# First version of a raw-Bass kernel for rotation folding, capacity-limited MoE routing and an eight-expert FFN with scatter-add

A Trainium2 kernel in raw Bass, reviewed for correctness before it was run.

## The reference

~~~python
import numpy as np
import jax
import jax.numpy as jnp
def _softmax(x, axis=-1):
    return jax.nn.softmax(x, axis=axis)
def _gelu(x):
    return jax.nn.gelu(x, approximate=True)
def _silu(x):
    return jax.nn.silu(x)
def _sigmoid(x):
    return jax.nn.sigmoid(x)
def _layernorm(x, axis=-1, eps=1e-05):
    m = jnp.mean(x, axis=axis, keepdims=True)
    v = jnp.var(x, axis=axis, keepdims=True)
    return (x - m) / jnp.sqrt(v + eps)
def _scatter_add(tgt, idx, src, axis=0):
    return tgt.at[idx].add(src)
def _segment_sum(src, seg, n):
    return jax.ops.segment_sum(src, seg, n)
kernel_name = 'mk_adaln_ffn_d1_seqx_r2_4e4282'
def setup_inputs(seed: int=0):
    np.random.seed(seed)
    _w = jnp.asarray
    def _rec_inputs():
        import jax
        import jax.numpy as jnp
        _rk = jax.random.key(seed)
        x = -0.0003929 + 0.9999 * jax.random.normal(jax.random.fold_in(_rk, 1), (8, 512, 512), jnp.float32)
        _lenS = 512 - jax.random.randint(jax.random.fold_in(_rk, 7), (8,), 0, max(1, 512 // 4) + 1, jnp.int32)
        _lenS2 = 512 - jax.random.randint(jax.random.fold_in(_rk, 8), (8,), 0, max(1, 512 // 4) + 1, jnp.int32)
        cond_256 = -0.0209273 + 1.04763 * jax.random.normal(jax.random.fold_in(_rk, 11), (8, 128), jnp.float32)
        return (x, cond_256)
    x, cond_256 = _rec_inputs()
    def _L0_cond_setup():
        import jax, jax.numpy as jnp
        import numpy as np
        EPS = 1e-08
        def hamilton(q1, q2):
            w1, x1, y1, z1 = (q1[..., i, :] for i in range(4))
            w2, x2, y2, z2 = (q2[..., i, :] for i in range(4))
            w = w1 * w2 - x1 * x2 - y1 * y2 - z1 * z2
            x = w1 * x2 + x1 * w2 + y1 * z2 - z1 * y2
            y = w1 * y2 - x1 * z2 + y1 * w2 + z1 * x2
            z = w1 * z2 + x1 * y2 - y1 * x2 + z1 * w2
            return jnp.stack([w, x, y, z], axis=-2)
        def _normalize(q):
            return q / jnp.sqrt(jnp.sum(q * q, axis=0, keepdims=True) + EPS)
        key = jax.random.key(seed)
        k1, k2, k3, k4 = jax.random.split(key, 4)
        B, T, d_model = (4, 2048, 512)
        quat_dim = d_model // 4
        x = jax.random.normal(k1, (B, T, d_model), dtype=jnp.float32)
        q_left = jax.random.normal(k2, (4, quat_dim), dtype=jnp.float32)
        q_right = jax.random.normal(k3, (4, quat_dim), dtype=jnp.float32)
        spectral_gate = jax.random.uniform(k4, (1, 1, 1, quat_dim), dtype=jnp.float32)
        return {'x': x, 'q_left': q_left, 'q_right': q_right, 'spectral_gate': spectral_gate}
    _L0_cond_all = _L0_cond_setup()
    _L0_cond_in = {k: v for k, v in _L0_cond_all.items() if k in ('q_right', 'spectral_gate')}
    del _L0_cond_all
    def _L0_ffn_setup():
        import math
        import jax, jax.numpy as jnp
        import numpy as np
        D_MODEL = 512
        NUM_EXPERTS = 8
        D_FF_EXPERT = max(64, int(D_MODEL * 4 * 0.25))
        THRESHOLD = 0.9
        CAP_FACTOR = 1.0
        INIT_STD = 0.02
        def _xmoe_route(probs):
            N, E = probs.shape
            order = jnp.argsort(-probs, axis=-1)
            p_sorted = jnp.take_along_axis(probs, order, axis=-1)
            csum = jnp.cumsum(p_sorted, axis=-1)
            reached = (csum >= THRESHOLD).at[:, -1].set(True)
            k_idx = jnp.argmax(reached, axis=-1)
            select_prefix = jnp.arange(E)[None, :] <= k_idx[:, None]
            rows = jnp.arange(N)[:, None]
            assign_mask = jnp.zeros((N, E), dtype=bool).at[rows, order].set(select_prefix)
            rank = jnp.arange(1, E + 1, dtype=probs.dtype)[None, :]
            R_sorted = jnp.where(select_prefix, p_sorted - rank, jnp.full_like(p_sorted, -1000000000.0))
            R = jnp.zeros((N, E), dtype=probs.dtype).at[rows, order].set(R_sorted)
            capacity = int(math.ceil(N / E) * CAP_FACTOR)
            C = min(capacity, N)
            tok_order = jnp.argsort(-R, axis=0)
            topC = tok_order[:C, :]
            keep = jnp.zeros((N, E), dtype=bool).at[topC, jnp.arange(E)[None, :]].set(True)
            final_mask = assign_mask & keep
            return jnp.where(final_mask, probs, jnp.zeros_like(probs))
        key = jax.random.key(seed)
        k_x, k_g, k_w1, k_w2 = jax.random.split(key, 4)
        B, T = (4, 1024)
        x = jax.random.normal(k_x, (B, T, D_MODEL), dtype=jnp.float32)
        bound = 1.0 / math.sqrt(D_MODEL)
        gate_w = jax.random.uniform(k_g, (NUM_EXPERTS, D_MODEL), minval=-bound, maxval=bound, dtype=jnp.float32)
        w1 = INIT_STD * jax.random.normal(k_w1, (NUM_EXPERTS, D_FF_EXPERT, D_MODEL), dtype=jnp.float32)
        w2 = INIT_STD * jax.random.normal(k_w2, (NUM_EXPERTS, D_MODEL, D_FF_EXPERT), dtype=jnp.float32)
        return {'x': x, 'gate_w': gate_w, 'w1': w1, 'w2': w2}
    _L0_ffn_all = _L0_ffn_setup()
    _L0_ffn_in = {k: v for k, v in _L0_ffn_all.items() if k in ('gate_w', 'w1', 'w2')}
    del _L0_ffn_all
    return {'x': x, 'cond_256': cond_256, 'L0_cond_q_right': _L0_cond_in['q_right'], 'L0_cond_spectral_gate': _L0_cond_in['spectral_gate'], 'L0_ffn_gate_w': _L0_ffn_in['gate_w'], 'L0_ffn_w1': _L0_ffn_in['w1'], 'L0_ffn_w2': _L0_ffn_in['w2']}
def reference(x, cond_256, L0_cond_q_right, L0_cond_spectral_gate, L0_ffn_gate_w, L0_ffn_w1, L0_ffn_w2):
    import jax
    import jax.numpy as jnp
    def _L0_cond_ref(x, q_left, q_right, spectral_gate):
        import jax, jax.numpy as jnp
        import numpy as np
        EPS = 1e-08
        def hamilton(q1, q2):
            w1, x1, y1, z1 = (q1[..., i, :] for i in range(4))
            w2, x2, y2, z2 = (q2[..., i, :] for i in range(4))
            w = w1 * w2 - x1 * x2 - y1 * y2 - z1 * z2
            x = w1 * x2 + x1 * w2 + y1 * z2 - z1 * y2
            y = w1 * y2 - x1 * z2 + y1 * w2 + z1 * x2
            z = w1 * z2 + x1 * y2 - y1 * x2 + z1 * w2
            return jnp.stack([w, x, y, z], axis=-2)
        def _normalize(q):
            return q / jnp.sqrt(jnp.sum(q * q, axis=0, keepdims=True) + EPS)
        B, T, d_model = x.shape
        quat_dim = d_model // 4
        x_quat = x.reshape(B, T, 4, quat_dim)
        x_spectral = jnp.fft.fft(x_quat, axis=1)
        x_filtered = jnp.fft.ifft(x_spectral * spectral_gate, axis=1).real.astype(x.dtype)
        q_left_n = _normalize(q_left)
        q_right_n = _normalize(q_right)
        conj_sign = jnp.array([1.0, -1.0, -1.0, -1.0], dtype=x.dtype)[:, None]
        q_right_conj = q_right_n * conj_sign
        x_right = hamilton(x_filtered, q_right_conj)
        x_rotated = hamilton(q_left_n, x_right)
        return x_rotated.reshape(B, T, d_model)
    def _L0_ffn_ref(x, gate_w, w1, w2):
        import math
        import jax, jax.numpy as jnp
        import numpy as np
        D_MODEL = 512
        NUM_EXPERTS = 8
        D_FF_EXPERT = max(64, int(D_MODEL * 4 * 0.25))
        THRESHOLD = 0.9
        CAP_FACTOR = 1.0
        INIT_STD = 0.02
        def _xmoe_route(probs):
            N, E = probs.shape
            order = jnp.argsort(-probs, axis=-1)
            p_sorted = jnp.take_along_axis(probs, order, axis=-1)
            csum = jnp.cumsum(p_sorted, axis=-1)
            reached = (csum >= THRESHOLD).at[:, -1].set(True)
            k_idx = jnp.argmax(reached, axis=-1)
            select_prefix = jnp.arange(E)[None, :] <= k_idx[:, None]
            rows = jnp.arange(N)[:, None]
            assign_mask = jnp.zeros((N, E), dtype=bool).at[rows, order].set(select_prefix)
            rank = jnp.arange(1, E + 1, dtype=probs.dtype)[None, :]
            R_sorted = jnp.where(select_prefix, p_sorted - rank, jnp.full_like(p_sorted, -1000000000.0))
            R = jnp.zeros((N, E), dtype=probs.dtype).at[rows, order].set(R_sorted)
            capacity = int(math.ceil(N / E) * CAP_FACTOR)
            C = min(capacity, N)
            tok_order = jnp.argsort(-R, axis=0)
            topC = tok_order[:C, :]
            keep = jnp.zeros((N, E), dtype=bool).at[topC, jnp.arange(E)[None, :]].set(True)
            final_mask = assign_mask & keep
            return jnp.where(final_mask, probs, jnp.zeros_like(probs))
        B, T, D = x.shape
        N = B * T
        xf = x.reshape(N, D)
        probs = jax.nn.softmax(xf @ gate_w.T, axis=-1)
        scores_sel = _xmoe_route(probs)
        h = jax.nn.gelu(jnp.einsum('nd,efd->enf', xf, w1), approximate=False)
        y_e = jnp.einsum('enf,edf->end', h, w2)
        y = jnp.einsum('ne,end->nd', scores_sel, y_e)
        return y.reshape(B, T, D)
    x = x + _L0_ffn_ref(_L0_cond_ref(x, cond_256, L0_cond_q_right, L0_cond_spectral_gate), L0_ffn_gate_w, L0_ffn_w1, L0_ffn_w2)
    return x
_drawn_inputs = setup_inputs
def setup_inputs(seed=0):
    import zlib
    import numpy as np
    out = dict(_drawn_inputs(seed))
    spreads = {}
    factors = {'cond_256': 7.649,
     'L0_cond_q_right': 7.571,
     'L0_cond_spectral_gate': 8.0,
     'L0_ffn_gate_w': 8.0,
     'L0_ffn_w1': 7.603,
     'L0_ffn_w2': 7.558}
    for name, (base, spread) in spreads.items():
        noise = np.random.default_rng([zlib.crc32(name.encode()), seed]).standard_normal(out[name].shape)
        drawn = base * np.exp(spread * noise) if base else spread * noise
        out[name] = jnp.asarray(drawn.astype(out[name].dtype))
    for name, factor in factors.items():
        out[name] = (out[name] * factor).astype(out[name].dtype)
    return out
~~~

## The kernel

A first version; none has passed the check yet.

The kernel folds the spectral gate and both quaternion rotations into the gate and first-layer weights, so the experts can work on gathered rows of the original x. It computes the softmax, ranks the experts per token, and finds each expert's capacity threshold with an eight-round, eight-way search shared by VectorE and ScalarE. One-hot matmuls then turn positions into gather and scatter tables. Each expert runs as float32r products split into high and low parts, and its scaled rows are scatter-added onto a copy of x, with all five engines ordered by hand-written semaphores.

~~~python
import numpy as np
from contextlib import ExitStack
import concourse.bass as bass
from concourse import mybir
FP32 = mybir.dt.float32
F32R = mybir.dt.float32r
FP16 = mybir.dt.float16
U32 = mybir.dt.uint32
I32 = mybir.dt.int32
ALU = mybir.AluOpType
ACT = mybir.ActivationFunctionType
AX = mybir.AxisListType
P = 128
B, T_SEQ, D = 8, 512, 512
N = B * T_SEQ
NT = N // P
E, F = 8, 512
CAP = N // E
C4 = D // P
F4 = F // P
S4 = CAP // P
TG = 512
NG = N // TG
XRING = 4
KV, KA = 4, 3
KT = KV + KA
ROUNDS = 8
TC = P // E
KEY_MID = 0.5
NA, NB = 32, 16
SPARE = CAP
NEPS = 1e-8
THRESHOLD = 0.9
KEY_ULP = 2.0 ** -24
FILLED = -6144.0
EMPTY = 8192.0
CF, NCF = {}, 0
for _name, _width in (("ident", P), ("sel", E), ("octet", NA), ("spare", S4), ("start", KT), ("need", KT),
                      ("step", ROUNDS * KT), ("offset", ROUNDS * KT)):
    CF[_name] = (NCF, NCF + _width)
    NCF += _width
CH = dict(tok=(0, NT), iota=(NT, NT + NA), spread=(NT + NA, NT + NA + P), ones=(NT + NA + P, NT + NA + 2 * P),
          chunks=(NT + NA + 2 * P, NT + NA + 3 * P), lower=(NT + NA + 3 * P, NT + NA + 4 * P))
NCH = CH["lower"][1]
NQ = 8 + 4 + 1 + C4 * E
SA = [[1, -1, -1, -1], [1, 1, -1, 1], [1, 1, 1, -1], [1, -1, 1, 1]]
SB = [[1, 1, 1, 1], [-1, 1, -1, 1], [-1, 1, 1, -1], [-1, -1, 1, 1]]
def build(nc, xt_d, x_d, small_d, w1_d, w2_d, cf_d, ch_d, out_d):
    probs_d = nc.dram_tensor("probs_scratch", (N * E, 1), FP32, kind="Internal").ap()
    ctx = ExitStack()
    with ctx:
        ctx.enter_context(nc.allow_low_precision(reason="counts up to 256 are exact in float16"))
        def sb(name, shape, dt=FP32):
            return ctx.enter_context(nc.sbuf_tensor(name, shape, dt))
        def sem(name):
            return ctx.enter_context(nc.semaphore(name))
        cf = sb("cf", [P, NCF])
        ch = sb("ch", [P, NCH], FP16)
        small = sb("small", [P, NQ])
        cfv = lambda k: cf[:, CF[k][0]:CF[k][1]]
        chv = lambda k: ch[:, CH[k][0]:CH[k][1]]
        sq = sb("sq", [P, 12])
        nrm = sb("nrm", [P, 8])
        qn = sb("qn", [P, 8])
        rotA = sb("rotA", [P, 4, 4])
        rotB = sb("rotB", [P, 4, 4])
        rot = sb("rot", [P, 4, 4])
        rtmp = sb("rtmp", [P, 4, 4])
        gfold = sb("gfold", [P, C4, E])
        gtmp = sb("gtmp", [P, C4, E])
        region = sb("region", [P, XRING * C4 * TG])
        xt = region[:, :].rearrange("p (r c n) -> p r c n", r=XRING, c=C4)
        before = region[:, 0:NT * E * E].rearrange("p (t e f) -> p t e f", e=E, f=E)
        mass = region[:, NT * E * E:2 * NT * E * E].rearrange("p (t e f) -> p t e f", e=E, f=E)
        lev = sb("lev", [P, E, NT * E], FP16)
        tk = lambda name: sb(name, [P, NT, E])
        cent, prob, rank, csum, arank, key = (tk(n) for n in ("cent", "prob", "rank", "csum", "arank", "key"))
        rmax = sb("rmax", [P, NT])
        rsum = sb("rsum", [P, NT])
        lowlev = sb("lowlev", [P, E, E])
        rstar = sb("rstar", [P, E])
        keys = sb("keys", [P, N // TC])
        hits = region[:, 0:KT * N // TC // 2].bitcast(FP16).rearrange("p (k n) -> p k n", k=KT)
        base = sb("base", [P, 2, KT])
        thr = sb("thr", [P, 2, KT])
        nxt = sb("nxt", [P, KT])
        cnt = sb("cnt", [P, 2, KT], FP16)
        passed = sb("passed", [P, KT])
        best = sb("best", [P, 1])
        tb = sb("tb", [P, E])
        mask = sb("mask", [P, 2, E, NT], FP16)
        seg = sb("seg", [P, 2 * E * NT])
        places = region[:, N // 2:N].rearrange("p (q e t) -> p q e t", e=E, t=NT)
        incl, pos, posi, pab = places[:, 0:2], places[:, 2:4], places[:, 4].bitcast(I32), places[:, 5:7].bitcast(I32)
        ab = sb("ab", [P, 2, E, NT], FP16)
        hotA = sb("hotA", [P, NT, NA], FP16)
        hotB = sb("hotB", [P, NT, 2 * NB], FP16)
        tabU = sb("tabU", [2 * NB, NA], FP16)
        tabV = sb("tabV", [P, NA])
        tabf = sb("tabf", [P, S4])
        scat = sb("scat", [P, E, S4], U32)
        gath = sb("gath", [P, E, S4], U32)
        pidx = sb("pidx", [P, E, S4], U32)
        ptmp = sb("ptmp", [P, 2, S4], U32)
        w1raw = sb("w1raw", [P, 2, C4, F])
        w2raw = sb("w2raw", [P, F4, D])
        w1rot = sb("w1rot", [P, C4, F])
        w1h = [sb(f"w1h{i}", [P, C4, F], F32R) for i in range(2)]
        w1l = [sb(f"w1l{i}", [P, C4, F], F32R) for i in range(2)]
        w2h = [sb(f"w2h{i}", [P, F4, D], F32R) for i in range(2)]
        w2l = [sb(f"w2l{i}", [P, F4, D], F32R) for i in range(2)]
        xg = sb("xg", [P, S4, D])
        xh = sb("xh", [P, C4, CAP], F32R)
        xl = sb("xl", [P, C4, CAP], F32R)
        hf = sb("hf", [P, 2, CAP])
        hh = sb("hh", [P, F4, CAP], F32R)
        hl = sb("hl", [P, F4, CAP], F32R)
        score = sb("score", [P, 2, S4])
        ysb = sb("ysb", [P, S4, D])
        bank = [ctx.enter_context(nc.psum_tensor(f"bank{i}", [P, 512], FP32)) for i in range(8)]
        xbank, hbank, ybank = bank[0:2], bank[2:4], bank[4:6]
        ubank, vbank = bank[6], bank[7]
        small_in, cf_in, ch_in = sem("small_in"), sem("cf_in"), sem("ch_in")
        xt_in = [sem(f"xt_in{i}") for i in range(XRING)]
        w1_in = [sem(f"w1_in{i}") for i in range(2)]
        w2_in = sem("w2_in")
        out_base, probs_out = sem("out_base"), sem("probs_out")
        squares, roots = sem("squares"), sem("roots")
        gate_folded, logits_mm = sem("gate_folded"), sem("logits_mm")
        dve_step = sem("dve_step")
        centred, exped, prob_ready = sem("centred"), sem("exped"), sem("prob_ready")
        lev_ready, lev_mm = sem("lev_ready"), sem("lev_mm")
        key_ready, key_mm = sem("key_ready"), sem("key_mm")
        thr_ready, cnt_v, cnt_a, cnt_mm = sem("thr_ready"), sem("cnt_v"), sem("cnt_a"), sem("cnt_mm")
        base_ready, tb_mm = sem("base_ready"), sem("tb_mm")
        mask_ready, prefix_mm = sem("mask_ready"), sem("prefix_mm")
        hot_ready, u_mm, u_ev, v_mm, slots_ready = (sem(n) for n in ("hot_ready", "u_mm", "u_ev", "v_mm", "slots_ready"))
        xg_in = sem("xg_in")
        score_in = [sem(f"score_in{i}") for i in range(2)]
        xt_mm, x_hi, x_lo = sem("xt_mm"), sem("x_hi"), sem("x_lo")
        w1_rot, w1_hi, w1_lo = sem("w1_rot"), sem("w1_hi"), sem("w1_lo")
        w2_hi, w2_lo = sem("w2_hi"), sem("w2_lo")
        h_mm, h_act, h_hi, h_lo = sem("h_mm"), sem("h_act"), sem("h_hi"), sem("h_lo")
        y_mm, y_ev = sem("y_mm"), sem("y_ev")
        added = [sem(f"added{i}") for i in range(S4)]
        block = ctx.enter_context(nc.Block())
        @block.sync
        def _(sp):
            sp.dma_start(small[:, :], small_d).then_inc(small_in, 16)
            def load_x(g):
                if g >= XRING:
                    sp.wait_ge(logits_mm, g - XRING + 1)
                sp.dma_start(xt[:, g % XRING], xt_d[g]).then_inc(xt_in[g % XRING], 16)
            def load_w1(e):
                if e >= 2:
                    sp.wait_ge(w1_rot, C4 * (e - 1))
                sp.dma_start(w1raw[:, e % 2], w1_d[e]).then_inc(w1_in[e % 2], 16)
            def load_w2(e):
                if e >= 1:
                    sp.wait_ge(w2_lo, e)
                sp.dma_start(w2raw[:, :, :], w2_d[e]).then_inc(w2_in, 16)
            for g in range(NG // 2):
                load_x(g)
            load_w1(0)
            for g in range(NG // 2, NG):
                load_x(g)
            sp.dma_start(ch[:, :], ch_d).then_inc(ch_in, 16)
            sp.dma_start(cf[:, :], cf_d).then_inc(cf_in, 16)
            load_w1(1)
            load_w2(0)
            sp.dma_start(out_d[0:N, :], x_d).then_inc(out_base, 16)
            sp.dma_start(out_d[N:N + SPARE, :], x_d[0:SPARE, :]).then_inc(out_base, 16)
            sp.wait_ge(prob_ready, 1)
            sp.dma_start(probs_d.rearrange("(p n) o -> p (n o)", p=P),
                         prob[:, :, :].rearrange("p t e -> p (t e)")).then_inc(probs_out, 16)
            for e in range(1, E):
                load_w2(e)
                if e + 1 < E:
                    load_w1(e + 1)
            for s in range(S4):
                sp.wait_ge(added[s], 16 * E)
        @block.gpsimd
        def _(pool):
            def gather(e):
                pool.wait_ge(slots_ready, e + 1)
                if e >= 1:
                    pool.wait_ge(xt_mm, C4 * e)
                for s in range(S4):
                    pool.indirect_dma_start(xg[:, s, :], None, x_d,
                                            bass.IndirectOffsetOnAxis(gath[:, e, s:s + 1], 0)).then_inc(xg_in, 16)
                for s in range(S4):
                    pool.indirect_dma_start(score[:, e % 2, s:s + 1], None, probs_d,
                                            bass.IndirectOffsetOnAxis(pidx[:, e, s:s + 1], 0)).then_inc(score_in[e % 2], 16)
            def scatter(e):
                for s in range(S4):
                    if e >= 1:
                        pool.wait_ge(added[s], 16 * e)
                for s in range(S4):
                    pool.wait_ge(y_ev, S4 * e + s + 1)
                    pool.indirect_dma_start(out_d, bass.IndirectOffsetOnAxis(scat[:, e, s:s + 1], 0),
                                            ysb[:, s, :], None, compute_op=ALU.add).then_inc(added[s], 16)
            pool.wait_ge(probs_out, 16)
            gather(0)
            for e in range(E):
                if e + 1 < E:
                    gather(e + 1)
                if e == 0:
                    pool.wait_ge(out_base, 32)
                scatter(e)
        @block.scalar
        def _(act):
            act.wait_ge(squares, 1)
            nc.scalar.activation(nrm[:, 2:4], nrm[:, 0:2], ACT.Sqrt).then_inc(roots, 1)
            def w1_high(e, j):
                act.wait_ge(w1_rot, C4 * e + j + 1)
                if e >= 2:
                    act.wait_ge(h_mm, F4 * (e - 1))
                nc.scalar.activation(w1h[e % 2][:, j, :], w1rot[:, j, :], ACT.Copy).then_inc(w1_hi, 1)
            def w2_high(e):
                act.wait_ge(w2_in, 16 * (e + 1))
                if e >= 2:
                    act.wait_ge(y_mm, S4 * (e - 1))
                nc.scalar.activation(w2h[e % 2][:, :, :], w2raw[:, :, :], ACT.Copy).then_inc(w2_hi, 1)
            def x_high(e):
                for j in range(C4):
                    act.wait_ge(xt_mm, C4 * e + j + 1)
                    nc.scalar.activation(xh[:, j, :], xbank[j % 2][:, :], ACT.Copy).then_inc(x_hi, 1)
            def hidden(e, f):
                n = F4 * e + f
                act.wait_ge(h_mm, n + 1)
                if n >= 2:
                    act.wait_ge(h_lo, n - 1)
                nc.scalar.activation(hf[:, n % 2, :], hbank[n % 2][:, :], ACT.Gelu).then_inc(h_act, 1)
                act.wait_ge(h_act, n + 1)
                if e >= 1:
                    act.wait_ge(y_mm, S4 * e)
                nc.scalar.activation(hh[:, f, :], hf[:, n % 2, :], ACT.Copy).then_inc(h_hi, 1)
            def y_out(e, s):
                n = S4 * e + s
                act.wait_ge(y_mm, n + 1)
                if s == 0:
                    act.wait_ge(score_in[e % 2], 16 * S4 * (e // 2 + 1))
                if e >= 1:
                    act.wait_ge(added[s], 16 * e)
                nc.scalar.activation(ysb[:, s, :], ybank[n % 2][:, :], ACT.Copy,
                                     scale=score[:, e % 2, s:s + 1]).then_inc(y_ev, 1)
            for j in range(C4):
                w1_high(0, j)
            act.wait_ge(centred, 1)
            nc.scalar.activation(cent[:, :, :], cent[:, :, :], ACT.Exp).then_inc(exped, 1)
            w2_high(0)
            for r in range(ROUNDS):
                act.wait_ge(thr_ready, r + 1)
                if r >= 2:
                    act.wait_ge(cnt_mm, r - 1)
                for k in range(KV, KT):
                    last = nc.scalar.activation(hits[:, k, :], keys[:, :], ACT.Sign, bias=thr[:, r % 2, k:k + 1],
                                                accum_out=cnt[:, r % 2, k:k + 1])
                last.then_inc(cnt_a, 1)
            x_high(0)
            for e in range(E):
                for f in range(F4):
                    hidden(e, f)
                if e + 1 < E:
                    for j in range(C4 - 1):
                        w1_high(e + 1, j)
                    x_high(e + 1)
                    w1_high(e + 1, C4 - 1)
                y_out(e, 0)
                if e + 1 < E:
                    w2_high(e + 1)
                for s in range(1, S4):
                    y_out(e, s)
        @block.vector
        def _(dve):
            steps = [0]
            def then(ins):
                steps[0] += 1
                ins.then_inc(dve_step, 1)
                dve.wait_ge(dve_step, steps[0])
            def rotate_w1(e, j):
                if j == 0:
                    dve.wait_ge(w1_in[e % 2], 16 * (e // 2 + 1))
                    if e >= 1:
                        dve.wait_ge(w1_lo, e)
                dst = w1rot[:, j, :]
                then(nc.vector.tensor_scalar(dst, w1raw[:, e % 2, 0, :], rot[:, 0, j:j + 1], None, ALU.mult))
                for i in range(1, C4):
                    ins = nc.vector.scalar_tensor_tensor(dst, w1raw[:, e % 2, i, :], rot[:, i, j:j + 1], dst,
                                                         ALU.mult, ALU.add)
                    if i < C4 - 1:
                        then(ins)
                ins.then_inc(w1_rot, 1)
            def w1_low(e):
                dve.wait_ge(w1_hi, C4 * (e + 1))
                nc.vector.tensor_tensor(w1l[e % 2][:, :, :], w1rot[:, :, :], w1h[e % 2][:, :, :].bitcast(FP32),
                                        ALU.subtract).then_inc(w1_lo, 1)
            def w2_low(e):
                dve.wait_ge(w2_hi, e + 1)
                nc.vector.tensor_tensor(w2l[e % 2][:, :, :], w2raw[:, :, :], w2h[e % 2][:, :, :].bitcast(FP32),
                                        ALU.subtract).then_inc(w2_lo, 1)
            def x_low(e):
                for j in range(C4):
                    dve.wait_ge(x_hi, C4 * e + j + 1)
                    nc.vector.tensor_tensor(xl[:, j, :], xbank[j % 2][:, :], xh[:, j, :].bitcast(FP32),
                                            ALU.subtract).then_inc(x_lo, 1)
            def h_low(e, f):
                n = F4 * e + f
                dve.wait_ge(h_hi, n + 1)
                nc.vector.tensor_tensor(hl[:, f, :], hf[:, n % 2, :], hh[:, f, :].bitcast(FP32),
                                        ALU.subtract).then_inc(h_lo, 1)
            def one_hots(e):
                if e >= 1:
                    dve.wait_ge(u_mm, e)
                nc.vector.tensor_tensor(hotA[:, :, :], ab[:, 0, e, :].unsqueeze(2).to_broadcast([P, NT, NA]),
                                        chv("iota").unsqueeze(1).to_broadcast([P, NT, NA]), ALU.is_equal)
                then(nc.vector.tensor_tensor(hotB[:, :, NB:], ab[:, 1, e, :].unsqueeze(2).to_broadcast([P, NT, NB]),
                                             chv("iota")[:, 0:NB].unsqueeze(1).to_broadcast([P, NT, NB]), ALU.is_equal))
                nc.vector.tensor_tensor(hotB[:, :, 0:NB], hotB[:, :, NB:],
                                        chv("tok").unsqueeze(2).to_broadcast([P, NT, NB]), ALU.mult).then_inc(hot_ready, 1)
            def table_rows(e):
                dve.wait_ge(u_mm, e + 1)
                nc.vector.tensor_copy(tabU[:, :], ubank[0:2 * NB, 0:NA]).then_inc(u_ev, 1)
            def slot_tables(e):
                dve.wait_ge(v_mm, e + 1)
                then(nc.vector.tensor_tensor(tabV[:, :], vbank[:, 0:NA], cfv("octet"), ALU.mult))
                then(nc.vector.tensor_reduce(tabf[:, :], tabV[:, :].rearrange("p (g c) -> p c g", c=S4), AX.X, ALU.add))
                nc.vector.scalar_tensor_tensor(scat[:, e, :], tabf[:, :], EMPTY, cfv("spare"), ALU.add, ALU.min)
                then(nc.vector.tensor_scalar(tabV[:, 0:S4], tabf[:, :], EMPTY, float(N - 1), ALU.add, ALU.min))
                then(nc.vector.tensor_copy(gath[:, e, :], tabV[:, 0:S4]))
                nc.vector.tensor_scalar(ptmp[:, 0, :], gath[:, e, :], P - 1, 8, ALU.bitwise_and, ALU.logical_shift_left)
                then(nc.vector.tensor_scalar(ptmp[:, 1, :], gath[:, e, :], 7, 3, ALU.logical_shift_right,
                                             ALU.logical_shift_left))
                nc.vector.scalar_tensor_tensor(pidx[:, e, :], ptmp[:, 0, :], e, ptmp[:, 1, :], ALU.bitwise_or,
                                               ALU.bitwise_or).then_inc(slots_ready, 1)
            nc.vector.memset(seg[:, :], 1.0)
            dve.wait_ge(small_in, 16)
            then(nc.vector.tensor_tensor(sq[:, :], small[:, 0:12], small[:, 0:12], ALU.mult))
            nc.vector.tensor_reduce(nrm[:, 0:1], sq[:, 0:8], AX.X, ALU.add)
            then(nc.vector.tensor_reduce(nrm[:, 1:2], sq[:, 8:12], AX.X, ALU.add))
            nc.vector.tensor_scalar(nrm[:, 0:2], nrm[:, 0:2], NEPS, None, ALU.add).then_inc(squares, 1)
            dve.wait_ge(roots, 1)
            then(nc.vector.reciprocal(nrm[:, 4:6], nrm[:, 2:4]))
            then(nc.vector.tensor_tensor(nrm[:, 4:6], nrm[:, 4:6], nrm[:, 0:2], ALU.mult))
            then(nc.vector.tensor_tensor(nrm[:, 4:6], nrm[:, 4:6], nrm[:, 2:4], ALU.add))
            then(nc.vector.tensor_scalar(nrm[:, 4:6], nrm[:, 4:6], 0.5, None, ALU.mult))
            then(nc.vector.reciprocal(nrm[:, 6:8], nrm[:, 4:6]))
            nc.vector.tensor_scalar(qn[:, 0:4], small[:, 0:4], nrm[:, 6:7], None, ALU.mult)
            then(nc.vector.tensor_scalar(qn[:, 4:8], small[:, 8:12], nrm[:, 7:8], None, ALU.mult))
            for i in range(4):
                for k in range(4):
                    nc.vector.tensor_scalar(rotA[:, i, k:k + 1], qn[:, i ^ k:(i ^ k) + 1], float(SA[i][k]), None, ALU.mult)
                    last = nc.vector.tensor_scalar(rotB[:, i, k:k + 1], qn[:, 4 + (i ^ k):5 + (i ^ k)],
                                                   float(SB[i][k]), small[:, 12:13], ALU.mult, ALU.mult)
            then(last)
            for k in range(4):
                dst = rot if k == 0 else rtmp
                then(nc.vector.tensor_tensor(dst[:, :, :], rotA[:, :, k].unsqueeze(2).to_broadcast([P, 4, 4]),
                                             rotB[:, k, :].unsqueeze(1).to_broadcast([P, 4, 4]), ALU.mult))
                if k:
                    then(nc.vector.tensor_tensor(rot[:, :, :], rot[:, :, :], rtmp[:, :, :], ALU.add))
            gw = small[:, 13:NQ].rearrange("p (c e) -> p c e", e=E)
            for i in range(C4):
                dst = gfold if i == 0 else gtmp
                then(nc.vector.tensor_tensor(dst[:, :, :], rot[:, i, :].unsqueeze(2).to_broadcast([P, C4, E]),
                                             gw[:, i, :].unsqueeze(1).to_broadcast([P, C4, E]), ALU.mult))
                if i:
                    ins = nc.vector.tensor_tensor(gfold[:, :, :], gfold[:, :, :], gtmp[:, :, :], ALU.add)
                    if i < C4 - 1:
                        then(ins)
            ins.then_inc(gate_folded, 1)
            nc.vector.memset(seg[:, :].rearrange("p (g t) -> p g t", t=NT)[:, :, 0:1], 0.0)
            for j in range(C4):
                rotate_w1(0, j)
            w1_low(0)
            dve.wait_ge(logits_mm, NG)
            logits = bank[0][:, 0:NT * E].rearrange("p (t e) -> p t e", e=E)
            then(nc.vector.tensor_reduce(rmax[:, :], logits, AX.X, ALU.max))
            nc.vector.tensor_tensor(cent[:, :, :], logits, rmax[:, :].unsqueeze(2).to_broadcast([P, NT, E]),
                                    ALU.subtract).then_inc(centred, 1)
            nc.vector.memset(before, 0.0)
            dve.wait_ge(exped, 1)
            then(nc.vector.tensor_reduce(rsum[:, :], cent[:, :, :], AX.X, ALU.add))
            then(nc.vector.reciprocal(rsum[:, :], rsum[:, :]))
            nc.vector.tensor_tensor(prob[:, :, :], cent[:, :, :], rsum[:, :].unsqueeze(2).to_broadcast([P, NT, E]),
                                    ALU.mult).then_inc(prob_ready, 1)
            dve.wait_ge(prob_ready, 1)
            for e in range(E):
                for lo, hi, op in ((0, e, ALU.is_ge), (e + 1, E, ALU.is_gt)):
                    if lo < hi:
                        last = nc.vector.tensor_tensor(before[:, :, e, lo:hi], prob[:, :, lo:hi],
                                                       prob[:, :, e:e + 1].to_broadcast([P, NT, hi - lo]), op)
            then(last)
            nc.vector.tensor_reduce(rank[:, :, :], before, AX.X, ALU.add)
            for e in range(E):
                last = nc.vector.tensor_tensor(mass[:, :, e, :], before[:, :, e, :], prob[:, :, :], ALU.mult)
            then(last)
            then(nc.vector.tensor_reduce(csum[:, :, :], mass, AX.X, ALU.add))
            nc.vector.tensor_scalar(csum[:, :, :], csum[:, :, :], THRESHOLD, 16.0, ALU.is_ge, ALU.mult)
            then(nc.vector.tensor_scalar(rank[:, :, :], rank[:, :, :], 1.0, None, ALU.add))
            then(nc.vector.tensor_tensor(arank[:, :, :], rank[:, :, :], csum[:, :, :], ALU.add))
            flat = arank[:, :, :].rearrange("p t e -> p (t e)")
            for r in range(E):
                last = nc.vector.tensor_scalar(lev[:, r, :], flat, float(r + 1), None, ALU.is_le)
            last.then_inc(lev_ready, 1)
            then(nc.vector.tensor_tensor(key[:, :, :], prob[:, :, :], rank[:, :, :], ALU.subtract))
            nc.vector.tensor_tensor(key[:, :, :], key[:, :, :], rank[:, :, :], ALU.add)
            then(nc.vector.tensor_scalar(csum[:, :, :], rank[:, :, :], 1.0, KEY_ULP, ALU.is_equal, ALU.mult))
            then(nc.vector.scalar_tensor_tensor(key[:, :, :], key[:, :, :], KEY_MID, csum[:, :, :], ALU.subtract, ALU.subtract))
            dve.wait_ge(lev_mm, 1)
            then(nc.vector.tensor_scalar(lowlev[:, :, :], bank[1][:, 0:E * E].rearrange("p (r e) -> p e r", e=E),
                                         float(CAP), None, ALU.is_lt))
            then(nc.vector.tensor_reduce(rstar[:, :], lowlev[:, :, :], AX.X, ALU.add))
            then(nc.vector.scalar_tensor_tensor(arank[:, :, :], rstar[:, :].unsqueeze(1).to_broadcast([P, NT, E]), 1.0,
                                                arank[:, :, :], ALU.add, ALU.subtract))
            then(nc.vector.scalar_tensor_tensor(key[:, :, :], arank[:, :, :], 4.0, key[:, :, :], ALU.mult, ALU.add))
            nc.vector.tensor_scalar(key[:, :, :], key[:, :, :], 2.0, -1.0, ALU.min, ALU.max).then_inc(key_ready, 1)
            dve.wait_ge(cf_in, 16)
            table = lambda k, r: cfv(k)[:, r * KT:(r + 1) * KT]
            nc.vector.tensor_copy(base[:, 0, :], cfv("start"))
            dve.wait_ge(key_mm, 1)
            nc.vector.tensor_copy(keys[:, :], bank[0][:, 0:N // TC])
            nc.vector.tensor_tensor(thr[:, 0, :], cfv("start"), table("offset", 0), ALU.add).then_inc(thr_ready, 1)
            dve.wait_ge(thr_ready, 1)
            for r in range(ROUNDS):
                now, new = r % 2, (r + 1) % 2
                if r + 1 < ROUNDS:
                    nc.vector.tensor_tensor(nxt[:, :], base[:, now, :], table("offset", r + 1), ALU.add)
                if r >= 2:
                    dve.wait_ge(cnt_mm, r - 1)
                for k in range(KV):
                    last = nc.vector.tensor_scalar(hits[:, k, :], keys[:, :], thr[:, now, k:k + 1], None, ALU.is_ge, ALU.add,
                                                   accum_out=cnt[:, now, k:k + 1])
                last.then_inc(cnt_v, 1)
                dve.wait_ge(cnt_mm, r + 1)
                then(nc.vector.scalar_tensor_tensor(passed[:, :], bank[1 + now][:, 0:KT], 0.0, cfv("need"), ALU.add,
                                                    ALU.is_ge, accum_out=best[:, :]))
                if r + 1 < ROUNDS:
                    nc.vector.scalar_tensor_tensor(thr[:, new, :], table("step", r), best[:, :], nxt[:, :], ALU.mult,
                                                   ALU.add).then_inc(thr_ready, 1)
                ins = nc.vector.scalar_tensor_tensor(base[:, new, :], table("step", r), best[:, :], base[:, now, :],
                                                     ALU.mult, ALU.add)
                if r + 1 < ROUNDS:
                    then(ins)
            ins.then_inc(base_ready, 1)
            dve.wait_ge(tb_mm, 1)
            then(nc.vector.tensor_copy(tb[:, :], bank[5][:, 0:E]))
            for m, op in enumerate((ALU.is_gt, ALU.is_equal)):
                ins = nc.vector.tensor_tensor(mask[:, m, :, :].rearrange("p e t -> p t e"), key[:, :, :],
                                              tb[:, :].unsqueeze(1).to_broadcast([P, NT, E]), op)
            ins.then_inc(mask_ready, 1)
            dve.wait_ge(prefix_mm, 2)
            total = bank[4][:, :]
            fl = lambda x: x[:, :, :, :].rearrange("p m e t -> p (m e t)")
            then(nc.vector.tensor_tensor_scan(fl(incl), seg[:, :], total, 0.0, ALU.mult, ALU.add))
            then(nc.vector.tensor_tensor(fl(pos), fl(incl), total, ALU.subtract))
            then(nc.vector.tensor_tensor(fl(pos), fl(pos), bank[3][:, :], ALU.add))
            then(nc.vector.tensor_tensor(pos[:, 1], pos[:, 1], incl[:, 0, :, NT - 1:NT].to_broadcast([P, E, NT]), ALU.add))
            then(nc.vector.scalar_tensor_tensor(fl(pos), fl(pos), -2.0 * N, fl(mask), ALU.add, ALU.mult))
            then(nc.vector.tensor_tensor(pos[:, 0], pos[:, 0], pos[:, 1], ALU.add))
            then(nc.vector.tensor_scalar(posi[:, :, :], pos[:, 0], 2.0 * N, None, ALU.add))
            nc.vector.tensor_scalar(pab[:, 0], posi[:, :, :], 4, None, ALU.logical_shift_right)
            then(nc.vector.tensor_scalar(pab[:, 1], posi[:, :, :], NB - 1, None, ALU.bitwise_and))
            then(nc.vector.tensor_copy(fl(ab), fl(pab)))
            for e in range(2):
                one_hots(e)
                table_rows(e)
                slot_tables(e)
            w2_low(0)
            x_low(0)
            for e in range(E):
                more = e + 1 < E
                if e:
                    w2_low(e)
                if e + 2 < E:
                    one_hots(e + 2)
                for f in range(F4):
                    if more and f < C4 - 1:
                        rotate_w1(e + 1, f)
                    h_low(e, f)
                if more:
                    x_low(e + 1)
                if e + 2 < E:
                    table_rows(e + 2)
                if more:
                    rotate_w1(e + 1, C4 - 1)
                    w1_low(e + 1)
                if e + 2 < E:
                    slot_tables(e + 2)
        @block.tensor
        def _(pe):
            ident = cfv("ident")
            def slot_rows(e):
                pe.wait_ge(hot_ready, e + 1)
                if e >= 1:
                    pe.wait_ge(u_ev, e)
                for t in range(NT):
                    last = nc.tensor.matmul(ubank[0:2 * NB, 0:NA], hotB[:, t, :], hotA[:, t, :],
                                            start=(t == 0), stop=(t == NT - 1))
                last.then_inc(u_mm, 1)
            def slot_spread(e):
                pe.wait_ge(u_ev, e + 1)
                if e >= 1:
                    pe.wait_ge(slots_ready, e)
                nc.tensor.matmul(vbank[:, 0:NA], chv("spread")[0:2 * NB, :], tabU[:, :],
                                 start=True, stop=True).then_inc(v_mm, 1)
            def transpose_x(e):
                pe.wait_ge(xg_in, 16 * S4 * (e + 1))
                for j in range(C4):
                    n = C4 * e + j
                    if n >= 2:
                        pe.wait_ge(x_lo, n - 1)
                    for s in range(S4):
                        last = nc.tensor.transpose(xbank[j % 2][:, s * P:(s + 1) * P], xg[:, s, j * P:(j + 1) * P], ident)
                    last.then_inc(xt_mm, 1)
            def split_product(dst, pairs):
                for i, ((ah, al), (bh, bl)) in enumerate(pairs):
                    nc.tensor.matmul(dst, ah, bh, start=(i == 0), stop=False)
                    nc.tensor.matmul(dst, ah, bl, start=False, stop=False)
                    last = nc.tensor.matmul(dst, al, bh, start=False, stop=(i == len(pairs) - 1))
                return last
            def layer1(e):
                pe.wait_ge(w1_lo, e + 1)
                pe.wait_ge(x_lo, C4 * (e + 1))
                for f in range(F4):
                    n = F4 * e + f
                    if n >= 2:
                        pe.wait_ge(h_act, n - 1)
                    fs = slice(f * P, (f + 1) * P)
                    split_product(hbank[n % 2][:, :], [((w1h[e % 2][:, j, fs], w1l[e % 2][:, j, fs]), (xh[:, j, :], xl[:, j, :]))
                                                       for j in range(C4)]).then_inc(h_mm, 1)
            def layer2(e, blocks):
                pe.wait_ge(w2_lo, e + 1)
                pe.wait_ge(h_lo, F4 * (e + 1))
                for s in blocks:
                    n = S4 * e + s
                    if n >= 2:
                        pe.wait_ge(y_ev, n - 1)
                    ss = slice(s * P, (s + 1) * P)
                    split_product(ybank[n % 2][:, :], [((hh[:, f, ss], hl[:, f, ss]), (w2h[e % 2][:, f, :], w2l[e % 2][:, f, :]))
                                                       for f in range(F4)]).then_inc(y_mm, 1)
            pe.wait_ge(gate_folded, 1)
            for g in range(NG):
                pe.wait_ge(xt_in[g % XRING], 16 * (g // XRING + 1))
                for u in range(TG // P):
                    t = g * (TG // P) + u
                    for j in range(C4):
                        last = nc.tensor.matmul(bank[0][:, t * E:(t + 1) * E], xt[:, g % XRING, j, u * P:(u + 1) * P],
                                                gfold[:, j, :], start=(j == 0), stop=(j == C4 - 1))
                last.then_inc(logits_mm, 1)
            pe.wait_ge(ch_in, 16)
            pe.wait_ge(lev_ready, 1)
            for t in range(NT):
                last = nc.tensor.matmul(bank[1][:, 0:E * E], chv("ones"), lev[:, :, t * E:(t + 1) * E],
                                        start=(t == 0), stop=(t == NT - 1))
            last.then_inc(lev_mm, 1)
            pe.wait_ge(cf_in, 16)
            pe.wait_ge(key_ready, 1)
            for c in range(NT // TC):
                last = nc.tensor.transpose(bank[0][:, c * P:(c + 1) * P],
                                           key[:, c * TC:(c + 1) * TC, :].rearrange("p t e -> p (t e)"), ident)
            last.then_inc(key_mm, 1)
            for r in range(ROUNDS):
                pe.wait_ge(cnt_v, r + 1)
                pe.wait_ge(cnt_a, r + 1)
                nc.tensor.matmul(bank[1 + r % 2][:, 0:KT], chv("chunks"), cnt[:, r % 2, :],
                                 start=True, stop=True).then_inc(cnt_mm, 1)
            pe.wait_ge(base_ready, 1)
            nc.tensor.matmul(bank[5][:, 0:E], base[:, ROUNDS % 2, 0:1].to_broadcast([P, P]), cfv("sel"),
                             start=True, stop=True).then_inc(tb_mm, 1)
            pe.wait_ge(mask_ready, 1)
            masks = mask[:, :, :, :].rearrange("p m e t -> p (m e t)")
            nc.tensor.matmul(bank[3][:, :], chv("lower"), masks, start=True, stop=True).then_inc(prefix_mm, 1)
            nc.tensor.matmul(bank[4][:, :], chv("ones"), masks, start=True, stop=True).then_inc(prefix_mm, 1)
            for e in range(2):
                slot_rows(e)
                slot_spread(e)
            transpose_x(0)
            for e in range(E):
                layer1(e)
                if e + 1 < E:
                    transpose_x(e + 1)
                if e + 2 < E:
                    slot_rows(e + 2)
                layer2(e, range(S4 // 2))
                if e + 2 < E:
                    slot_spread(e + 2)
                layer2(e, range(S4 // 2, S4))
def shape_constants():
    p = np.arange(P)
    cf = np.zeros((P, NCF), np.float32)
    ch = np.zeros((P, NCH), np.float16)
    cf[:, slice(*CF["ident"])] = np.eye(P)
    cf[:, slice(*CF["sel"])] = p[:, None] == np.arange(E)[None]
    k = np.arange(KT)
    act = k >= KV
    sign = np.where(act, -1.0, 1.0)
    cf[:, slice(*CF["start"])] = -KEY_MID * sign
    cf[:, slice(*CF["need"])] = np.where(act, 2.0 * CAP - N, CAP)
    for r in range(ROUNDS):
        step = float(KT + 1) ** -(r + 1)
        cf[:, CF["step"][0] + r * KT:CF["step"][0] + (r + 1) * KT] = sign * step
        cf[:, CF["offset"][0] + r * KT:CF["offset"][0] + (r + 1) * KT] = sign * ((k + 1) * step - act * KEY_ULP / 2)
    cf[:, slice(*CF["octet"])] = np.arange(NA)[None] // S4 == p[:, None] % (P // NB)
    cf[:, slice(*CF["spare"])] = N + p[:, None] * S4 + np.arange(S4)[None]
    ch[:, slice(*CH["tok"])] = np.arange(NT)[None] * P + p[:, None] - N // 2
    ch[:, slice(*CH["iota"])] = np.arange(NA)[None]
    b_of_p = p // (P // NB)
    spread = np.zeros((P, P))
    for b in range(NB):
        spread[b] = b_of_p == b
        spread[NB + b] = (b_of_p == b) * FILLED
    ch[:, slice(*CH["spread"])] = spread
    ch[:, slice(*CH["ones"])] = 1
    ch[:, slice(*CH["chunks"])] = p[:, None] % E == p[None] % E
    ch[:, slice(*CH["lower"])] = p[:, None] < p[None]
    return cf, ch
def kernel(x, cond_256, L0_cond_q_right, L0_cond_spectral_gate, L0_ffn_gate_w, L0_ffn_w1, L0_ffn_w2):
    import concourse.bacc as bacc
    from concourse.bass_utils import run_bass_kernel_spmd
    rows = np.ascontiguousarray(np.asarray(x).reshape(N, D))
    xt = np.ascontiguousarray(rows.reshape(NG, TG, C4, P).transpose(0, 3, 2, 1))
    gw = np.asarray(L0_ffn_gate_w).reshape(E, C4, P).transpose(2, 1, 0).reshape(P, C4 * E)
    small = np.ascontiguousarray(np.concatenate(
        [np.asarray(cond_256).T, np.asarray(L0_cond_q_right).T, np.asarray(L0_cond_spectral_gate).reshape(P, 1), gw], axis=1))
    w1 = np.ascontiguousarray(np.asarray(L0_ffn_w1).reshape(E, F, C4, P).transpose(0, 3, 2, 1))
    w2 = np.ascontiguousarray(np.asarray(L0_ffn_w2).reshape(E, D, F4, P).transpose(0, 3, 2, 1))
    cf, ch = shape_constants()
    nc = bacc.Bacc("TRN2", target_bir_lowering=False, num_devices=1)
    arrays, aps = {}, []
    for name, a in (("xt", xt), ("x", rows), ("small", small), ("w1", w1), ("w2", w2), ("cf", cf), ("ch", ch)):
        arrays[f"in_{name}"] = a
        aps.append(nc.dram_tensor(f"in_{name}", a.shape, mybir.dt.from_np(a.dtype), kind="ExternalInput").ap())
    out = nc.dram_tensor("out", (N + SPARE, D), FP32, kind="ExternalOutput").ap()
    build(nc, *aps, out)
    r = run_bass_kernel_spmd(nc, [arrays], core_ids=[0])
    return np.asarray(r.results[0]["out"])[0:N].reshape(B, T_SEQ, D)
~~~

## The check

The check is the build for the chip, then a run in the instruction-level simulator with its race detector on. The run must end, and the outputs must be finite and agree with the reference within bounds. The ways it can end:

A. it passes
B. a data race: two accesses to the same memory (SBUF, PSUM or DRAM) that nothing orders, a PSUM bank conflict among them
C. a semaphore race: a wait that different increments can meet, or an increment or clear that is not ordered with a wait and can change what the wait sees
D. deadlock or hang: instructions wait on each other for ever, whether the build finds the cycle, the simulator stops, or the run times out
E. NaN or inf turns up in an output or on the way
F. wrong values: finite, but they differ from the reference by more than the check allows
G. a read of memory that was never written or still holds another tile's data, or an access out of bounds
H. the build refuses the kernel: no space, an operand or instruction that the hardware rules do not allow, or a check of the builder such as low-precision accumulation
I. the chip stops the program with an error

## The review, before the run

**DRAM output.** `scatter(e)` waits `added[s]` ≥ 16·e for all four s, and the first scatter also waits `out_base` ≥ 32. Adds of different experts are therefore ordered. Within one expert, four scatter-adds into `out_d` are in flight together. Their rows are disjoint: each slot holds one token, and an empty slot goes to `N + p*S4 + s`, at most 4607 of 4608 rows. This is sound if the detector uses real rows, and flagged if it uses the whole access pattern. It deserves the least trust.

**Gather buffers.** `xg` is rewritten after `xt_mm` ≥ 4e and read after `xg_in` ≥ 64(e+1), so increments of two experts cannot mix. `score[e%2]` is refilled by `gather(e+2)`. Pool issues that after `scatter(e)`, which waited for every `y_ev` of expert e. Safe.

**Aliases in `region`.** `before` and `mass` overlay xt slots 0 and 1. They are written only after `dve.wait_ge(logits_mm, NG)`. ScalarE writes `hits` after `thr_ready`, which follows the last read of `before`. `places` reuses `mass` on the same engine, with `then` between.

**PSUM.** The logit groups share bank 0 but run one after another, so a `start` never clears an open group. Bank 0 passes to the key transposes through `key_ready`. Banks 1 and 2 alternate for the counts; PE's write for round r+2 needs `cnt_v` r+3, which follows DVE's read. `xbank` is freed by `x_lo` ≥ n-1, `hbank` by `h_act`, `ybank` by `y_ev`, `ubank` by `u_ev`, `vbank` by `slots_ready`. No two engines share a bank unordered.

**Weights and activations.** `w1rot` waits `w1_lo` ≥ e. `w1h` waits `h_mm` ≥ 4(e-1), `w2h` waits `y_mm` ≥ 4(e-1), and `hh` waits `y_mm` ≥ 4e. `w2raw` reloads after `w2_lo` ≥ e. `xh` and `xl` follow transposes that PE issues after `layer1` of the previous expert. DVE uses `ch` without waiting on `ch_in`, but `lev_mm` comes from a matmul behind that wait.

**Same-engine reads on VectorE.** Each dependent read is preceded by `then` or another engine's reply, or by VectorE's own wait on `prob_ready` or `thr_ready`. `nxt`, `best`, `tabV` and `ptmp` were followed over two trips.

**Deadlock.** In iteration e, `table_rows(e+2)` needs `slot_rows(e+2)`, which PE issues after `transpose_x(e+1)` and before `layer2`. `w1_high(e+1, 3)` needs `rotate_w1(e+1, 3)`, which follows `table_rows`. The chain is acyclic, and Pool's gathers need only results of earlier iterations.

**Routing arithmetic.** `SA` and `SB` match both Hamilton products, including the conjugate. Normalisation uses all eight conditioning rows. `(p-rank)+rank` reproduces the reference rounding. Boundary keys lie in [-0.5, 0.5) on a 2^-24 grid, and 8^8 = 2^24 covers it. ScalarE's half-step offsets are representable from round 1 on; its need of 2·512-4096 = -3072 is right. Equal keys take places in token order. Token codes -2048…2047 and -6144 are exact in float16. `pidx` = (tok&127)<<8 | (tok>>7)<<3 | e matches the probability layout.

**Space.** The SBUF tensors come to about 208,500 bytes per partition. The Trainium skill's SBUF page leaves about 208 KiB (212,992 bytes) after the DMA scratch. The margin is about 4.5 KB. PSUM uses exactly eight banks.

**Doubtful operands.** These are the integer immediate `e` in a bitwise `scalar_tensor_tensor`, the float16 `accum_out` under `allow_low_precision`, the [P,8,8] moving operand against a [P,64] output, and the stride-0 stationary operand. None breaks a rule visible here.

**Numerics.** The three-term split keeps near-float32 products, and `ACT.Gelu` matches the exact GELU. Key spacing near a capacity boundary is about 1e-3 against errors near 1e-6, so a routing flip is unlikely. Every gathered index is in bounds, and `probs_d` is fully written before it is read.

A 52%, B 14%, C 3%, D 4%, E 2%, F 9%, G 3%, H 12%, I 1%

Forecast: A

## The result

The version passed the check.

## Why

The pass is the only run shown. What follows comes from reading the code, and no run with a part left out exists.

**Scatter-adds.** A token can sit in slot column s for one expert and in another column for the next. Waiting only for the same column would therefore leave two read-modify-writes of one row of `out_d` unordered. `scatter(e)` first runs `pool.wait_ge(added[s], 16 * e)` for all four s, and only then issues its adds. `y_out` needs only its own `added[s]`, because it protects only `ysb[:, s, :]`. Within one expert the rows are distinct: filled slots hold different tokens, and empty slots go to `N + p*S4 + s`. The Trainium skill's page "DMA: Bandwidth & Descriptors" says repeated indices in one accumulating scatter lose additions, and the `spare` table avoids that. Narrowing the first loop to `s = 0` would break the order of expert 7's adds after expert 6's (not run).

**Order of work across engines.** In iteration e, ScalarE runs `x_high(e + 1)` before `w1_high(e + 1, C4 - 1)`. VectorE runs `x_low(e + 1)` before `rotate_w1(e + 1, C4 - 1)`. If ScalarE took the last `w1_high` first, it would wait for that rotation on VectorE. VectorE would be held earlier in its own order, in `x_low`, which waits for `x_hi` from the `x_high` that ScalarE had not reached. The split `range(C4 - 1)` avoids this cycle (the swapped order was not run).

**Shared bytes in `region`.** `before` covers xt slot 0 and `mass` slot 1, 2048 floats each. Both are written after `dve.wait_ge(logits_mm, NG)`. `hits` takes 896 floats of the first part after `thr_ready`; `places` takes exactly the second. Groups 4 and 5 are the last to use slots 0 and 1, so a wait for fewer than six groups could overwrite data that TensorE still reads; the wait for all `NG` is needed because the next instruction reads every logit in `bank[0]`.

**Semaphores with several increments.** `xg_in` counts 64 per expert. The next gather waits for `xt_mm`, which TensorE raises only after its wait on `xg_in`, so two experts' increments cannot mix. `score_in` is split by parity, and `gather(e+2)` follows `scatter(e)`, which waited for every `y_ev` of expert e.

**Same-engine reads on VectorE.** Not every write has its own `then`. For example, `key + rank` has none, but the next instruction has one before `key` is read. The order relies on VectorE completing instructions in sequence.

**Threshold search.** Eight rounds of eight intervals give 8^8 = 2^24 steps over [-0.5, 0.5), the grid of the boundary keys. From round 1 on, ScalarE's thresholds sit half a grid step (`KEY_ULP / 2`) lower, so `Sign` never sees zero there and its sum is 2·count − 4096. That matches the `need` of 2·512 − 4096 = −3072. Without the half step, an equal key would count as zero and bias the sum. Surplus ties take positions of 512 or more, so `hotA` matches none of its 32 values and they are dropped.

**Space.** The declared tensors add up to 208,356 bytes per partition before padding.

The pass does not settle how the race detector treats four accumulating scatters in flight. It may compare actual rows, or it may not compare them at all. Nor does it show how far any probability lay from the 0.9 threshold or from a capacity boundary.

## On a chip

The Trainium skill's page "ScalarE: Activation LUTs" measures `exp` up to 165 ULP from the true value, about 1e-5 relative, so a token close to the 0.9 threshold or a capacity boundary could be routed differently on a chip. Nothing shown says whether the simulator reproduces that error, or how the three-term float32r products compare on hardware.

## The review in hindsight

The forecast was right. The steps that decided it were the count of `added[s]` over all four columns with disjoint rows inside one expert, the acyclic chain through `table_rows`, `slot_rows` and `w1_high`, and the check of grid and thresholds in the search.

Three places were thinner than the verdict suggests. "Each dependent read is preceded by `then` or another engine's reply" is true only if a `then` on a later instruction also covers earlier ones. `key + rank` followed by the `csum` instruction shows this, and the review did not say so.

The deadlock section called the chain acyclic without naming ScalarE's order of `x_high(e+1)` before the last `w1_high`, which is part of what keeps it so.

The error of "near 1e-6" was set against the key spacing without using the measured error of `exp` on the ScalarE page. That did not change the outcome of this check, but it could matter on a chip.

The place given the least trust, the four scatters in flight, was the reasonable choice. The pass shows that it was not flagged, but not why.

## What to carry to other kernels

Where an accumulating scatter writes rows chosen at run time, order each batch after all earlier batches, because a row can move to another column of the table; keep the rows distinct within one DMA, and across accumulating DMAs that are in flight together, as the DMA page requires. Check the padding too: here each empty slot has a spare row of its own. When several in-order engines exchange work inside one loop, write out each engine's order for one trip and follow every wait to its producer, since swapping two calls on one engine can close a cycle. Where one buffer is viewed under several names, compute each view's range and name the wait that ends the earlier use.
